# A change to a kernel

A Trainium2 kernel in raw Bass. Each change is traced through the code before it is run; then its result is given, and at the end why.

## The inputs

From the reference program:

~~~python
kernel_name = 'mk_prb_d1_jaxref_r8_17d8d5'
_drawn_inputs = setup_inputs
def setup_inputs(seed: int=0):
    np.random.seed(seed)
    _w = jnp.asarray
    def _L0_attn_setup():
        import jax, jax.numpy as jnp
        import numpy as np
        D_MODEL = 128
        NUM_HEADS = 16
        D_HEAD = 64
        N_CTX = 256
        BATCH = 4
        NEG_INF = -10000000000.0
        key = jax.random.key(seed)
        k1, k2, k3, k4, k5 = jax.random.split(key, 5)
        s = 1.0 / np.sqrt(D_MODEL).astype(np.float32)
        x = jax.random.normal(k1, (BATCH, N_CTX, D_MODEL), dtype=jnp.float32)
        W_K = jax.random.normal(k2, (NUM_HEADS, D_HEAD, D_MODEL), dtype=jnp.float32) * s
        W_Q = jax.random.normal(k3, (NUM_HEADS, D_HEAD, D_MODEL), dtype=jnp.float32) * s
        W_V = jax.random.normal(k4, (NUM_HEADS, D_HEAD, D_MODEL), dtype=jnp.float32) * s
        W_O = jax.random.normal(k5, (D_MODEL, NUM_HEADS * D_HEAD), dtype=jnp.float32) * s
        return {'x': x, 'W_K': W_K, 'W_Q': W_Q, 'W_V': W_V, 'W_O': W_O}
    _L0_attn_in = _L0_attn_setup()
    def _L0_ffn_setup():
        import jax, jax.numpy as jnp
        import numpy as np
        NUM_EXPERTS_TOTAL = 9
        TOP_K = 2
        key = jax.random.key(seed)
        k0, k1, k2, k3, k4 = jax.random.split(key, 5)
        B, S, H, I = (2, 256, 128, 352)
        E = NUM_EXPERTS_TOTAL
        x = jax.random.normal(k0, (B, S, H), dtype=jnp.float32)
        Wr = jax.random.normal(k1, (H, E), dtype=jnp.float32) * 0.02
        Wg = jax.random.normal(k2, (E, H, I), dtype=jnp.float32) * 0.02
        Wu = jax.random.normal(k3, (E, H, I), dtype=jnp.float32) * 0.02
        Wd = jax.random.normal(k4, (E, I, H), dtype=jnp.float32) * 0.02
        return {'x': x, 'Wr': Wr, 'Wg': Wg, 'Wu': Wu, 'Wd': Wd}
    _L0_ffn_in = _L0_ffn_setup()
    _d = {'L0_attn_x': _L0_attn_in['x'], 'L0_attn_W_K': _L0_attn_in['W_K'], 'L0_attn_W_Q': _L0_attn_in['W_Q'], 'L0_attn_W_V': _L0_attn_in['W_V'], 'L0_attn_W_O': _L0_attn_in['W_O'], 'L0_ffn_Wr': _L0_ffn_in['Wr'], 'L0_ffn_Wg': _L0_ffn_in['Wg'], 'L0_ffn_Wu': _L0_ffn_in['Wu'], 'L0_ffn_Wd': _L0_ffn_in['Wd']}
    _x0 = _d['L0_attn_x']
    _d['L0_attn_x'] = jax.random.normal(jax.random.fold_in(jax.random.key(seed), 1), (2, 1024, 128), dtype=_x0.dtype)
    del _x0
    return _d
def setup_inputs(seed=0):
    import zlib
    import numpy as np
    out = dict(_drawn_inputs(seed))
    spreads = {}
    factors = {'L0_ffn_Wr': 8.0, 'L0_ffn_Wg': 8.0, 'L0_ffn_Wu': 8.0, 'L0_ffn_Wd': 8.0}
    for name, (base, spread) in spreads.items():
        noise = np.random.default_rng([zlib.crc32(name.encode()), seed]).standard_normal(out[name].shape)
        drawn = base * np.exp(spread * noise) if base else spread * noise
        out[name] = jnp.asarray(drawn.astype(out[name].dtype))
    for name, factor in factors.items():
        out[name] = (out[name] * factor).astype(out[name].dtype)
    return out
~~~

## The kernel

This version passes the check below. Parts that the changes do not touch are left out, as marked.

~~~python
from contextlib import ExitStack
import concourse.bass as bass
from concourse import mybir
ALU = mybir.AluOpType
ACT = mybir.ActivationFunctionType
AX_X = mybir.AxisListType.X
F32 = mybir.dt.float32
F32R = mybir.dt.float32r
BF16 = mybir.dt.bfloat16
F16 = mybir.dt.float16
I32 = mybir.dt.int32
P = 128
# ... lines 13 to 26 left out
):
    BATCH, S, D = x.shape
    HEADS, DH, _ = W_K.shape
    E, _, I = Wg.shape
    T = BATCH * S
    TT = T // P
    QT = S // P
    BLK = 512
    TB = T // BLK
    TPB = BLK // P
    QB = S // BLK
    PAIRS = HEADS // 2
    MT = -(-I // P)
    IP = MT * P
    ILAST = I - (MT - 1) * P
    assert D == P and 2 * DH == P and BATCH == 2 and S == 1024 and MT == 3 and E % 3 == 0
    x_tiles = x.rearrange("b (t p) d -> p (b t) d", p=P)
    out_tiles = out.rearrange("b (t p) d -> p (b t) d", p=P)
    w_pairs = [w.rearrange("(a two) h d -> a (two h) d", two=2) for w in (W_Q, W_K, W_V)]
    SUBS = (2 * T + E * (P - 1)) // P
    xn_dram = nc.dram_tensor("xn_dram", [T, D], F32).ap()
    y_dram = nc.dram_tensor("y_dram", [SUBS * P, D], F32).ap()
    def wait(eng, sem, value):
        if value > 0:
            eng.wait_ge(sem, value)
    with ExitStack() as ctx:
        def sb(name, shape, dt=F32, stack=None):
            return (stack or ctx).enter_context(nc.sbuf_tensor(name, shape, dt))
        def psum(name, shape):
            return ctx.enter_context(nc.psum_tensor(name, shape, F32))
        def sem(name):
            return ctx.enter_context(nc.semaphore(name))
        ps_big = psum("ps_big", [P, 2, 2 * BLK])
        ps_mid = psum("ps_mid", [P, 2, BLK])
        ps_z = psum("ps_z", [P, BLK])
        ps_misc = psum("ps_misc", [P, BLK])
        xT_hi = sb("xT_hi", [P, T], F32R)
        xT_lo = sb("xT_lo", [P, T], F32R)
        res = sb("res", [P, TT, D])
        early = ExitStack()
        xT = sb("xT", [P, T], stack=early)
        early.close()
        early = ExitStack()
        row_hot = sb("row_hot", [P, P, 2 * TT], F16, early)
        early.close()
# ... lines 72 to 74 left out
        causal_bf = sb("causal_bf", [P, P], BF16)
        eps_col = sb("eps_col", [P, 1])
        unused = sb("unused", [P, 3])
        raw_qkv = sb("raw_qkv", [P, 3, D])
        raw_o = sb("raw_o", [P, P])
        early = ExitStack()
# ... lines 81 to 86 stand in the diff
        def q_stack(b):
            return [sb(f"q_st{b}{h}", [P, S], F32R) for h in range(2)]
        def k_stack(b):
            return [sb(f"k_st{b}{h}", [P, 2, S], F32R) for h in range(2)]
        def v_stack(b):
            return sb(f"v_st{b}", [P, QT, 2, 2, DH], F32R)
        w_hi = sb("w_hi", [P, 3, P], F32R)
        w_lo = sb("w_lo", [P, 3, P], F32R)
        q_parts = sb("q_parts", [P, 2, S], F32R)
        k_parts = sb("k_parts", [P, 2, S], F32R)
        early = ExitStack()
        xn = sb("xn", [P, TT, D], stack=early)
        early.close()
        early = ExitStack()
        sub_hot = sb("sub_hot", [P, SUBS, 2 * TT], F16, early)
        early.close()
        part_raw = [sb(f"part_raw{j}", [P, BLK]) for j in range(2)]
        vT = sb("vT", [P, S])
        v_st = [v_stack(0)]
        early = ExitStack()
        raw_gu = [sb(f"raw_gu{j}", [P, 2, I], stack=early) for j in range(5)]
        raw_d = [sb(f"raw_d{j}", [P, MT, D], stack=early) for j in range(5)]
        early.close()
# ... lines 110 to 113 left out
        moe = ExitStack()
        stats = sb("stats", [P, TT, 6], stack=moe)
        meanvar = sb("meanvar", [P, TT, 2], stack=moe)
        std = sb("std", [P, TT], stack=moe)
        rstd = sb("rstd", [P, TT], stack=moe)
        wr_sb = sb("wr_sb", [P, E], stack=moe)
        rank = sb("rank", [P, TT, E], stack=moe)
        logit = sb("logit", [P, TT, E], stack=moe)
        prob = sb("prob", [P, TT, E], stack=moe)
        left = sb("left", [P, TT, E], stack=moe)
        pick = sb("pick", [P, 2, TT, E], stack=moe)
        vote = sb("vote", [P, TT, E], stack=moe)
        vote_bf = sb("vote_bf", [P, TT, E], BF16, moe)
        top = sb("top", [P, 4, TT], stack=moe)
        cw = sb("cw", [P, TT, E], stack=moe)
        before_bf = sb("before_bf", [P, P], BF16, moe)
        ones_bf = sb("ones_bf", [P, P], BF16, moe)
        sub_nof = sb("sub_nof", [P, SUBS], stack=moe)
        step_no = sb("step_no", [P, TT], stack=moe)
        tok_no = sb("tok_no", [P, 2 * TT], F16, moe)
        not_after = sb("not_after", [P, E, E], stack=moe)
        many = sb("many", [P, E, TT], stack=moe)
        subs = sb("subs", [P, E], stack=moe)
        sums = sb("sums", [P, E, E], stack=moe)
        sub_end = sb("sub_end", [P, E], stack=moe)
        first = sb("first", [P, E], stack=moe)
        place = sb("place", [P, TT, E], stack=moe)
        picked = sb("picked", [P, 2, TT, E], stack=moe)
        posf = sb("posf", [P, 2, TT], stack=moe)
# ... lines 143 to 146 left out
        ended = sb("ended", [P, SUBS, E], stack=moe)
        expf = sb("expf", [P, SUBS], stack=moe)
        exp_i = sb("exp_i", [P, SUBS], I32, moe)
        tok_i = sb("tok_i", [P, SUBS], I32, moe)
        gu_w = sb("gu_w", [P, E, 4 * I], F32R, moe)
        d_w = sb("d_w", [P, E, MT * 2 * D], F32R, moe)
# ... lines 153 to 158 stand in the diff
        early.close()
# ... lines 160 to 165 stand in the diff
        q_st.append(q_stack(1))
        k_st.append(k_stack(1))
        v_st.append(v_stack(1))
        probs = [sb(f"probs{j}", [P, S]) for j in range(4)]
        AREA = 2 * (QT + 2)
        pT_hi = sb("pT_hi", [P, 1 + 2 * AREA, P], F32R)
        pT_lo = sb("pT_lo", [P, 1 + 2 * AREA, P], F32R)
        z_sum = [sb(f"z_sum{j}", [P, BLK]) for j in range(QB)]
        z_hi = [sb(f"z_hi{j}", [P, BLK], F32R) for j in range(QB)]
# ... lines 175 to 181 stand in the diff
        exp_ready = sem("exp_ready"); tok_summed = sem("tok_summed"); tok_ready = sem("tok_ready"); pos_ready = sem("pos_ready")
        xg_in = [sem(f"xg_in{j}") for j in range(4)]
        xgT_ready = sem("xgT_ready"); xghi_done = sem("xghi_done"); xglo_done = sem("xglo_done")
        hT_ready = sem("hT_ready"); hThi_done = sem("hThi_done"); hTlo_done = sem("hTlo_done")
        y_done = sem("y_done"); y_out = [sem(f"y_out{j}") for j in range(4)]
        yg_in = [sem(f"yg_in{j}") for j in range(4)]; res_done = sem("res_done"); pool_step = sem("pool_step")
        const_made = sem("const_made"); pool_order = sem("pool_order"); dve_order = sem("dve_order")
        var_done = sem("var_done"); std_done = sem("std_done"); xn_done = sem("xn_done")
        xT_ready = sem("xT_ready"); xT_copied = sem("xT_copied"); xhi_done = sem("xhi_done"); xlo_done = sem("xlo_done")
        logit_ready = sem("logit_ready"); shifted = sem("shifted"); exped = sem("exped")
        cw_done = sem("cw_done"); weighed = sem("weighed")
        whi_done = sem("whi_done"); wlo_pool = sem("wlo_pool"); wlo_dve = sem("wlo_dve")
        gate_ready = sem("gate_ready"); up_ready = sem("up_ready"); silu_done = sem("silu_done")
        hid_done = sem("hid_done"); down_done = sem("down_done")
        pads_zero = sem("pads_zero"); down_zero = sem("down_zero")
        proj_filled = sem("proj_filled"); proj_copied = sem("proj_copied"); proj_split = sem("proj_split")
        part_rounded = sem("part_rounded"); pool_split = sem("pool_split")
        stacked = {name: sem(f"stacked_{name}") for name in ("q0", "q1", "k0", "k1")}
        s_ready = sem("s_ready"); max_done = sem("max_done"); exp_done = sem("exp_done")
        rden_done = sem("rden_done"); normed = sem("normed")
        t_ready = sem("t_ready"); pT_copied = sem("pT_copied"); pT_split = sem("pT_split")
        pv_done = sem("pv_done"); z_moved = sem("z_moved"); z_summed = sem("z_summed")
        zhi_done = sem("zhi_done"); zlo_done = sem("zlo_done")
        o_ready = sem("o_ready"); o_added = sem("o_added")
        acc_turned = sem("acc_turned"); out_made = sem("out_made")
        z_bank = [ps_z[:, :], ps_big[:, 1, BLK:2 * BLK]]
# ... lines 208 to 214 stand in the diff
            return wlo_dve, DVE_LO.index((e, part)) + 1
        def rows_of(t, e, part):
            return t[:, e, part * 2 * I:(part + 1) * 2 * I]
        def down_of(e, part, rows=slice(0, P), tiles=slice(0, MT - 1)):
            return d_w[rows, e, :].rearrange("p (m two d) -> p m two d", m=MT, two=2)[:, tiles, part, :]
# ... lines 220 to 227 left out
        FIRST_BANK = {"wqkv": ps_z[:, :], "q0": xT_bank[0], "q1": xT_bank[1], "k0": xT_bank[2], "k1": xT_bank[3],
                      "v0": ps_z[:, :], "v1": ps_mid[:, 0, :], "t0": ps_z[:, :], "t1": ps_mid[:, 0, :]}
# ... lines 230 to 256 left out
        def steps(table, p):
            for b in range(2):
                for kind, arg, off in table:
                    up, half = divmod(b + off, 2)
                    name = arg if kind in "MC" else ""
                    live = name not in ("wo", "wqkv") or name == ("wo", "wqkv")[half]
                    at = 2 * (p + up) + half
                    live = live and 0 <= at < 2 * PAIRS
                    if at == 2 * PAIRS - 1 and name and name[0] != "o":
# ... lines 266 to 326 left out
        def _(sp):
# ... lines 328 to 331 left out
            def load_expert(e):
                j = e % RAWS
                if e >= RAWS:
                    sp.wait_ge(*lo_done(e - RAWS, "g"))
                    sp.wait_ge(*lo_done(e - RAWS, "d"))
                sp.dma_start(raw_gu[j][:, 0, :], Wg[e]).then_inc(raw_in[j], 16)
                sp.dma_start(raw_gu[j][:, 1, :], Wu[e]).then_inc(raw_in[j], 16)
                wd = Wd[e]
                sp.dma_start(raw_d[j][:, 0:MT - 1, :], wd[0:(MT - 1) * P].rearrange("(m r) c -> r m c", r=P)).then_inc(raw_in[j], 16)
                sp.dma_start(raw_d[j][0:ILAST, MT - 1, :], wd[(MT - 1) * P:I]).then_inc(raw_in[j], 16)
# ... lines 342 to 346 left out
            def stack_part(b, name, h, half):
                cols = slice(int(name[1]) * BLK, (int(name[1]) + 1) * BLK)
                rows, dst = slice(DH * h, DH * (h + 1)), slice(DH * half, DH * (half + 1))
                if name[0] == "q":
                    sp.dma_start(q_st[b][h][dst, cols].bitcast(F32), q_parts[rows, half, cols].bitcast(F32)).then_inc(stacked[name], 16)
                else:
                    sp.dma_start(k_st[b][h][dst, :, cols].bitcast(F32), k_parts[rows, :, cols].bitcast(F32)).then_inc(stacked[name], 16)
            def stack(p, b):
                before, made = (p, 0) if b == 1 else (p - 1, 1)
                for name in MISC_ORDER:
                    if name[0] not in "qk":
                        continue
                    wait(sp, *part_done(before, made, name))
                    for h in range(2):
# ... lines 361 to 374 stand in the diff
            sp.wait_ge(wlo_dve, len(DVE_LO))
            first = [(name, h, half) for name in ("q0", "q1", "k0", "k1") for h in range(2) for half in range(2)]
            for n in range(SUBS):
                sp.wait_ge(y_done, n + 1)
                sp.dma_start(y_dram[n * P:(n + 1) * P, :], y_sb[n % 4][:]).then_inc(y_out[n % 4], 16)
                if n < len(first):
                    stack_part(0, *first[n])
            def iteration(p, last):
                if not last:
                    wait(sp, proj_filled, proj_count(p - 1, 1, "wqkv"))
                    load_qkv(p + 1)
                stack(p, 1)
                if not last:
                    wait(sp, proj_filled, proj_count(p, 0, "wo"))
                    load_o(p + 1)
                    stack(p + 1, 0)
# ... lines 391 to 398 left out
        def _(pool):
# ... lines 400 to 412 left out
            pool.affine_select(out=before_bf[:], in_=before_bf[:], compare_op=ALU.is_ge, fill=1.0, base=0,
                               pattern=[[-1, P]], channel_multiplier=1).then_inc(const_made, 1)
            pool.affine_select(out=not_after[:], in_=not_after[:], compare_op=ALU.is_ge, fill=1.0, base=-1,
                               pattern=[[-1, E], [1, E]], channel_multiplier=0).then_inc(const_made, 1)
            pool.memset(ones_bf[:], 1.0).then_inc(const_made, 1)
# ... lines 418 to 425 stand in the diff
            pool.iota(step_no[:], [[P, TT]], base=0, channel_multiplier=0, allow_small_or_imprecise_dtypes=True)
            pool.iota(tok_no[:], [[0, 2], [P, TT]], base=0, channel_multiplier=1, allow_small_or_imprecise_dtypes=True).then_inc(const_made, 2)
            def split_weights(e, part):
                j = e % RAWS
                if part == "g":
                    pool.wait_ge(whi_done, 3 * e + 1)
                    pool.tensor_tensor(rows_of(gu_w, e, 1), raw_gu[j][:].rearrange("p a c -> p (a c)"),
                                       rows_of(gu_w, e, 0).bitcast(F32), ALU.subtract).then_inc(wlo_pool, 1)
                else:
                    pool.wait_ge(whi_done, 3 * e + 3)
                    pool.tensor_tensor(down_of(e, 1), raw_d[j][:, 0:MT - 1, :], down_of(e, 0).bitcast(F32), ALU.subtract)
                    last = slice(MT - 1, MT)
                    pool.tensor_tensor(down_of(e, 1, slice(0, ILAST), last), raw_d[j][0:ILAST, last, :],
                                       down_of(e, 0, slice(0, ILAST), last).bitcast(F32), ALU.subtract).then_inc(wlo_pool, 1)
            pool.wait_ge(xn_done, TT)
            split_weights(0, "g")
            pool.wait_ge(voted, 1)
            split_weights(0, "d")
            split_weights(1, "g")
            split_weights(1, "d")
            pool.wait_ge(exp_ready, 1)
            split_weights(2, "g")
            split_weights(2, "d")
            pool.wait_ge(tok_ready, 1)
            pool.wait_ge(xn_out, 16 * TB)
            for n in range(SUBS):
                wait(pool, xgT_ready, n - 3)
                pool.indirect_dma_start(xg[n % 4][:], None, xn_dram, bass.IndirectOffsetOnAxis(tok_i[:, n:n + 1], 0)).then_inc(xg_in[n % 4], 16)
            pool.memset(acc[:], 0.0).then_inc(acc_zero, 1)
            pool.wait_ge(down_done, SUBS)
            pool.memset(pT_hi[:, 0, :].bitcast(F32), 0.0)
            pool.memset(pT_lo[:, 0, :].bitcast(F32), 0.0).then_inc(pads_zero, 1)
            def fetch_y(p, k):
                t = 2 * p + k % 2
                pool.indirect_dma_start(yg[k][:], None, y_dram, bass.IndirectOffsetOnAxis(pos_i[:, k // 2, t:t + 1], 0)).then_inc(yg_in[k], 16)
            def add_y(p, k):
                c, t = k // 2, 2 * p + k % 2
                pool.wait_ge(yg_in[k], 16 * (p + 1))
                pool.tensor_tensor(yg[k][:], yg[k][:], w_tok[:, c, t:t + 1].to_broadcast([P, D]), ALU.mult).then_inc(pool_step, 1)
                pool.wait_ge(pool_step, 4 * p + k + 1)
                pool.tensor_tensor(res[:, t, :], res[:, t, :], yg[k][:], ALU.add).then_inc(res_done, 1)
# ... lines 467 to 497 left out
            for p in range(-1, PAIRS + 1):
                if p == 0:
                    for j in range(4):
                        pool.wait_ge(y_out[j], 16 * (SUBS // 4))
# ... lines 502 to 505 left out
        def _(act):
            def split_expert(e, gate_up=True, down=True):
                j = e % RAWS
                act.wait_ge(raw_in[j], 64 * (e // RAWS + 1))
# ... lines 510 to 514 left out
            def round_gate_up(e, j):
                nc.scalar.activation(rows_of(gu_w, e, 0), raw_gu[j][:].rearrange("p a c -> p (a c)"), ACT.Copy).then_inc(whi_done, 1)
            def round_down(e, j):
                nc.scalar.activation(down_of(e, 0), raw_d[j][:, 0:MT - 1, :], ACT.Copy).then_inc(whi_done, 1)
                last = slice(MT - 1, MT)
                nc.scalar.activation(down_of(e, 0, slice(0, ILAST), last), raw_d[j][0:ILAST, last, :], ACT.Copy).then_inc(whi_done, 1)
            def copy_proj(p, b, name, bank=ps_misc[:, :]):
# ... lines 522 to 530 left out
                elif name[0] in POOLED and p >= 0:
                    c = int(name[1])
                    wait(act, pool_split, pooled_count(p, b, name) - 2)
# ... lines 534 to 578 left out
            def round_x(n):
                act.wait_ge(xgT_ready, n + 1)
                wait(act, up_ready, n - 1)
                nc.scalar.activation(xg_hi[n % 2][:], ps_misc[:, 0:P], ACT.Copy).then_inc(xghi_done, 1)
            def gate(n):
                act.wait_ge(gate_ready, n + 1)
                wait(act, hid_done, n - 1)
                nc.scalar.activation(silu[n % 2][:], ps_big[:, n % 2, 0:I], ACT.Silu).then_inc(silu_done, 1)
            def round_h(n):
                act.wait_ge(hT_ready, n + 1)
                wait(act, down_done, n - 1)
                nc.scalar.activation(hT_hi[n % 2][:], ps_mid[:, n % 2, 0:IP], ACT.Copy).then_inc(hThi_done, 1)
# ... lines 591 to 599 left out
            def exp(p, n):
# ... lines 601 to 604 left out
                else:
                    wait(act, t_ready, group_count(p - 1, n - 4 + 2 * UPH))
                nc.scalar.activation(probs[n % 4][:, 0:width], ps_big[:, n % 2, off:off + width], ACT.Exp,
                                     bias=neg_max[:, n:n + 1], accum_out=den[:, n:n + 1]).then_inc(exp_done, 1)
            def copy_probs(p, n, g):
                i, job = UNITS[n % UPH][1], job_of(n)
                if n % 4 == 0 and g == 0:
                    wait(act, pv_done, pv_count(p, n // UPH, job - 3))
# ... lines 613 to 620 left out
            def move_z(p, b, z):
# ... lines 622 to 624 left out
                wait(act, zlo_done, zl_count(p, b, j) - 2)
                nc.scalar.activation(z_sum[j][DH * h:DH * (h + 1), :], z_bank[z % 2][other, :], ACT.Copy).then_inc(z_moved, 1)
            def copy_z(p, b, j):
                act.wait_ge(z_summed, z_count(p, b, 3 - j))
                wait(act, o_ready, o_count(p, b, j) - 2)
                nc.scalar.activation(z_hi[j][:], z_sum[j][:], ACT.Copy).then_inc(zhi_done, 1)
            preload(ACT.Exp, 2)
            act.wait_ge(down_done, SUBS)
# ... lines 633 to 650 left out
        def _(dve):
# ... lines 652 to 684 left out
            nc.vector.memset(d_w[:, :, (MT - 1) * 2 * D:MT * 2 * D].bitcast(F32), 0.0).then_inc(down_zero, 1)
# ... lines 686 to 704 left out
            def split_weights(e, part):
                j = e % RAWS
                if part == "g":
                    dve.wait_ge(whi_done, 3 * e + 1)
                    nc.vector.tensor_tensor(rows_of(gu_w, e, 1), raw_gu[j][:].rearrange("p a c -> p (a c)"),
                                            rows_of(gu_w, e, 0).bitcast(F32), ALU.subtract).then_inc(wlo_dve, 1)
                else:
                    dve.wait_ge(whi_done, 3 * e + 3)
                    nc.vector.tensor_tensor(down_of(e, 1), raw_d[j][:, 0:MT - 1, :], down_of(e, 0).bitcast(F32), ALU.subtract)
                    last = slice(MT - 1, MT)
                    nc.vector.tensor_tensor(down_of(e, 1, slice(0, ILAST), last), raw_d[j][0:ILAST, last, :],
                                            down_of(e, 0, slice(0, ILAST), last).bitcast(F32), ALU.subtract).then_inc(wlo_dve, 1)
# ... lines 717 to 737 left out
            nc.vector.tensor_tensor(vote_bf[:], pick[:, 0], pick[:, 1], ALU.add).then_inc(voted, 1)
# ... lines 739 to 750 left out
            then(nc.vector.tensor_reduce(posf[:], picked[:], AX_X, ALU.add))
# ... lines 752 to 758 left out
            then(nc.vector.tensor_tensor(sub_hot[:], sub_h[:].unsqueeze(1).to_broadcast([P, SUBS, 2 * TT]), sub_no[:], ALU.is_equal))
            nc.vector.tensor_tensor(sub_hot[:], sub_hot[:], tok_no[:].unsqueeze(1).to_broadcast([P, SUBS, 2 * TT]), ALU.mult).then_inc(sub_scaled, 1)
            nc.vector.tensor_tensor(row_hot[:], row_h[:].unsqueeze(1).to_broadcast([P, P, 2 * TT]), row_no[:], ALU.is_equal).then_inc(row_ready, 1)
            then(nc.vector.tensor_tensor(ended[:], sub_end[:].unsqueeze(1).to_broadcast([P, SUBS, E]),
                                         sub_nof[:].unsqueeze(2).to_broadcast([P, SUBS, E]), ALU.is_le))
            then(nc.vector.tensor_reduce(expf[:], ended[:], AX_X, ALU.add))
# ... lines 765 to 768 left out
            nc.vector.tensor_copy(tok_i[:], ps_mid[:, 1, 0:SUBS]).then_inc(tok_ready, 1)
            for e, part in DVE_LO[:8]:
                split_weights(e, part)
            def weigh(step):
                if step == 0:
                    nc.vector.tensor_tensor(vote[:], pick[:, 0], pick[:, 1], ALU.add).then_inc(weighed, 1)
                if step == 1:
                    dve.wait_ge(exped, 1)
                    dve.wait_ge(weighed, 1)
                    nc.vector.tensor_tensor(left[:], vote[:], prob[:], ALU.mult).then_inc(weighed, 1)
                if step == 2:
                    dve.wait_ge(weighed, 2)
                    nc.vector.tensor_reduce(top[:, 3, :], left[:], AX_X, ALU.add).then_inc(weighed, 1)
                if step == 3:
                    dve.wait_ge(weighed, 3)
                    nc.vector.reciprocal(top[:, 2, :], top[:, 3, :]).then_inc(weighed, 1)
                if step == 4:
                    dve.wait_ge(weighed, 4)
                    nc.vector.tensor_tensor(cw[:], left[:], spread(top[:, 2, :]), ALU.mult).then_inc(weighed, 1)
                if step == 5:
                    dve.wait_ge(weighed, 5)
                    nc.vector.tensor_tensor(picked[:], cw[:].unsqueeze(1).to_broadcast([P, 2, TT, E]), pick[:], ALU.mult).then_inc(weighed, 1)
                if step == 6:
                    dve.wait_ge(weighed, 6)
                    nc.vector.tensor_reduce(w_tok[:], picked[:], AX_X, ALU.add).then_inc(cw_done, 1)
            def split_x(n):
                dve.wait_ge(xghi_done, n + 1)
                nc.vector.tensor_tensor(xg_lo[n % 2][:], ps_misc[:, 0:P], xg_hi[n % 2][:].bitcast(F32), ALU.subtract).then_inc(xglo_done, 1)
            def hidden(n):
                dve.wait_ge(silu_done, n + 1)
                dve.wait_ge(up_ready, n + 1)
                wait(dve, hT_ready, n - 1)
                nc.vector.tensor_tensor(hid[n % 2][:, 0:I], ps_big[:, n % 2, BLK:BLK + I], silu[n % 2][:], ALU.mult).then_inc(hid_done, 1)
# ... lines 802 to 831 stand in the diff
            def split_probs(p, n, g):
                i, job = UNITS[n % UPH][1], job_of(n)
                count = group_count(p, n) - i // TPB + g
                tiles = min(TPB, i + 1 - g * TPB)
                bank = group_bank(n, g)
                dve.wait_ge(pT_copied, count)
                t = pT_tile(job, g * TPB, i % 2)
                at = slice(t, t + 2 * tiles - 1, 2)
                nc.vector.tensor_tensor(pT_lo[:, at, :], ps_mid[:, bank, 0:tiles * P].rearrange("p (t q) -> p t q", t=tiles),
                                        pT_hi[:, at, :].bitcast(F32), ALU.subtract).then_inc(pT_split, 1)
            def sum_z(p, b, z):
# ... lines 843 to 845 left out
                nc.vector.tensor_tensor(z_sum[j][rows, :], z_bank[z % 2][rows, :], z_sum[j][rows, :], ALU.add).then_inc(z_summed, 1)
            def add_o(p, b, j):
                dve.wait_ge(o_ready, o_count(p, b, j))
                blk = slice(b * S + j * BLK, b * S + (j + 1) * BLK)
                nc.vector.tensor_tensor(acc[:, blk], ps_misc[:, :], acc[:, blk], ALU.add).then_inc(o_added, 1)
            def add_x(b, j):
# ... lines 852 to 855 left out
                nc.vector.tensor_tensor(res[:, tiles, :], ps_misc[:, :].rearrange("p (t d) -> p t d", t=TPB),
                                        res[:, tiles, :], ALU.add).then_inc(out_made, 1)
            def iteration(p):
                for kind, arg, at, b, live in steps(DVE_ORDER, p):
                    if kind == "C" and not live and (at, b) == (PAIRS - 1, 1):
                        for j in TURN_AT.get(arg, []):
# ... lines 862 to 868 stand in the diff
                    if kind == "L":
                        k, g = arg.split(".")
                        split_probs(at, b * UPH + int(k), int(g))
                    if kind == "Z":
                        sum_z(at, b, int(arg))
                    if kind == "C" and arg[0] == "o":
                        add_o(at, b, int(arg[1]))
                    if kind == "C" and arg[0] != "o":
                        split_proj(at, b, arg)
# ... lines 878 to 884 left out
        def _(pe):
            def product(dst, w, m, start=True, stop=True):
                nc.tensor.matmul(dst, w[0], m[0], start=start, stop=False, skip_group_check=True)
                nc.tensor.matmul(dst, w[1], m[0], start=False, stop=False, skip_group_check=True)
                return nc.tensor.matmul(dst, w[0], m[1], start=False, stop=stop, skip_group_check=True)
            def fill_proj(name, half_next, bank=ps_misc[:, :]):
# ... lines 891 to 895 left out
                elif name[0] in "qkv":
                    m, c = "qkv".index(name[0]), int(name[1])
                    blk = slice(half_next * S + c * BLK, half_next * S + (c + 1) * BLK)
# ... lines 899 to 904 left out
            def keep_warm(dst, count):
                for _ in range(count):
                    nc.tensor.matmul(dst, w_hi[:, 0, :], xT_hi[:, 0:BLK], start=True, stop=True, skip_group_check=True)
            pe.wait_ge(const_made, 3)
            for _ in range(64):
                nc.tensor.matmul(ps_mid[:, 1, 0:P], ident_bf[:], ident_bf[:], start=True, stop=True, skip_group_check=True)
# ... lines 911 to 929 left out
            for name in PROJ_FIRST[1:]:
                if name == "t0":
                    pe.wait_ge(proj_copied, 7)
                if name == "k1":
                    pe.wait_ge(voted, 1)
                    counts = ps_mid[:, 1, 0:(TT + 1) * E]
                    nc.tensor.matmul(counts[:, 0:TT * E], before_bf[:], vote_bf[:].rearrange("p t e -> p (t e)"), start=True, stop=False, skip_group_check=True)
                    for t in range(TT):
                        ins = nc.tensor.matmul(counts[:, (t + 1) * E:].rearrange("p (t e) -> p t e", e=E), ones_bf[:],
                                               vote_bf[:, t:t + 1, :].to_broadcast([P, TT - t, E]), start=False, stop=t == TT - 1, skip_group_check=True)
                    ins.then_inc(counted, 1)
                fill_proj(name, 0, FIRST_BANK[name])
            keep_warm(ps_misc[:, :], 14)
            pe.wait_ge(sub_scaled, 1)
            pe.wait_ge(row_ready, 1)
            for t in range(2 * TT):
                ins = nc.tensor.matmul(ps_mid[:, 1, 0:SUBS], row_hot[:, :, t], sub_hot[:, :, t], start=t == 0, stop=t == 2 * TT - 1, skip_group_check=True)
# ... lines 947 to 950 left out
            keep_warm(ps_z[:, :], 12)
            def turn_x(n):
                pe.wait_ge(xg_in[n % 4], 16 * (n // 4 + 1))
                wait(pe, xglo_done, n)
                nc.tensor.transpose(ps_misc[:, 0:P], xg[n % 4][:], ident[:]).then_inc(xgT_ready, 1)
            def gate_up(n):
                v = pe.value_load(exp_i[0:1, n:n + 1], min_val=0, max_val=E - 1)
                def w(k):
                    return gu_w[:, bass.ds(v, 1), k * I:(k + 1) * I].rearrange("p a c -> p (a c)")
                pe.wait_ge(xglo_done, n + 1)
                wait(pe, hid_done, n - 1)
                for k, done in ((0, gate_ready), (1, up_ready)):
                    dst = ps_big[:, n % 2, k * BLK:k * BLK + I]
                    nc.tensor.matmul(dst, xg_hi[n % 2][:], w(2 + k), start=True, stop=False, skip_group_check=True)
                    nc.tensor.matmul(dst, xg_hi[n % 2][:], w(k), start=False, stop=False, skip_group_check=True)
                    nc.tensor.matmul(dst, xg_lo[n % 2][:], w(k), start=False, stop=True, skip_group_check=True).then_inc(done, 1)
                return v
            def turn_h(n):
                pe.wait_ge(hid_done, n + 1)
                wait(pe, hTlo_done, n - 1)
                for mt in range(MT):
                    cols = slice(mt * P, (mt + 1) * P)
                    ins = nc.tensor.transpose(ps_mid[:, n % 2, cols], hid[n % 2][:, cols], ident[:])
                ins.then_inc(hT_ready, 1)
            def down(n, v):
# ... lines 976 to 1004 stand in the diff
                for c in range(i // TPB + 1):
                    if n % UPH == 0:
                        pe.wait_ge(stacked[f"k{c}"], 64 * (2 * p + half + 1))
                        pe.wait_ge(stacked[f"q{c}"], 64 * (2 * p + half + 1))
                wait(pe, exp_done, unit_count(p, n) - 2)
                off, width, parts = score_cols(i)
                diag = off + width - P
                w = q_st[half][h][:, i * P:(i + 1) * P]
                for c0, c1 in parts:
                    masked = c0 <= diag < c1
                    if masked:
                        nc.tensor.matmul(ps_big[:, n % 2, diag:diag + P], ident_bf[:], causal_bf[:],
                                         start=True, stop=False, skip_group_check=True)
                    for part in range(2):
# ... lines 1019 to 1024 stand in the diff
                    pe.wait_ge(normed, unit_count(p, n))
                count = group_count(p, n) - i // TPB + g
                bank = group_bank(n, g)
                wait(pe, pT_split, count - 2)
                for c in range(min(TPB, i + 1 - g * TPB)):
# ... lines 1030 to 1032 left out
            def probs_v(p, b, job, k0, k1):
                h, m = JOBS[job]
                if k0 == 0:
                    pe.wait_ge(pT_split, group_count(p, b * UPH + last_unit(job)))
                    if job % 4 < 2:
                        wait(pe, z_summed, z_count(p, b, 2 * (job // 4) + job % 2) - 2)
# ... lines 1039 to 1043 left out
                for kt in range(k0, k1):
                    t = pT_tile(job, kt, 0)
                    at = slice(t, t + 2) if kt < tiles - 1 else slice(0, t + 2, t + 1)
                    w = v_st[b][:, kt, h, :, :].rearrange("p a c -> p (a c)")
                    nc.tensor.matmul(dst, w, pT_hi[:, at, :], start=kt == 0, stop=False, skip_group_check=True)
                    ins = nc.tensor.matmul(dst, w, pT_lo[:, at, :], start=False, stop=kt == tiles - 1, skip_group_check=True)
# ... lines 1050 to 1052 left out
            def misc_free():
                if last_misc:
                    s, value = last_misc.pop()
                    wait(pe, s, value)
# ... lines 1057 to 1068 left out
            def output(p, b, j):
# ... lines 1070 to 1073 left out
                product(ps_misc[:, :], (wo_hi[:], wo_lo[:]), (z_hi[j][:], z_lo[j][:])).then_inc(o_ready, 1)
                last_misc.append((o_added, o_count(p, b, j)))
            def turn_sum(b, j):
                misc_free()
                pe.wait_ge(o_added, o_count(PAIRS - 1, b, j))
                for t in range(TPB):
                    cols = slice(b * S + j * BLK + t * P, b * S + j * BLK + (t + 1) * P)
# ... lines 1081 to 1087 stand in the diff
                    if kind == "M" and not live and (at, b) == (PAIRS - 1, 1):
                        for j in TURN_AT.get(arg, []):
# ... lines 1090 to 1096 stand in the diff
                        turn_probs(at, b * UPH + int(k), int(g))
                    if kind == "V":
                        job, piece = arg.split(".")
                        probs_v(at, b, int(job), *PIECES[2 * JOBS[int(job)][1] + 2][int(piece)])
                    if kind == "M" and arg[0] == "o":
                        output(at, b, int(arg[1]))
# ... lines 1103 to 1108 stand in the diff
            for j in OUTS:
                turn_sum(1, j)
_INS = ["L0_attn_x", "L0_attn_W_K", "L0_attn_W_Q", "L0_attn_W_V", "L0_attn_W_O",
        "L0_ffn_Wr", "L0_ffn_Wg", "L0_ffn_Wu", "L0_ffn_Wd"]
_OUTS = [((2, 1024, 128), "float32")]
def kernel(**inputs):
# ... lines 1115 to 1120 left out
    for name in _INS:
        a = _np.ascontiguousarray(inputs[name])
        arrays[f"in_{name}_dram"] = a
        args.append(nc.dram_tensor(f"in_{name}_dram", a.shape, _mybir.dt.from_np(a.dtype), kind="ExternalInput").ap())
    for i, (shape, dtype) in enumerate(_OUTS):
        dt = _mybir.dt.from_np(_np.dtype(dtype))
        args.append(nc.dram_tensor(f"out_{i}_dram", shape, dt, kind="ExternalOutput").ap())
# ... lines 1128 to 1131 left out
~~~

## The check

Each version is built for the chip and then run in the instruction-level simulator with its race detector on. The run must end, and the outputs must be finite and agree with the reference within bounds. A version can fail by a data race, a semaphore race, a deadlock, NaN or inf, wrong values, a read of memory that it has not written, or a refusal by the build. The simulator fills memory that was never written with NaN and refuses most reads of bytes that still belong to an earlier tile.

## Change 1, to the kernel above

~~~diff
--- before.py
+++ after.py
@@ -81,6 +81,9 @@
         sub_no = sb("sub_no", [P, SUBS, 2 * TT], F16, early)
         early.close()
         y_sb = [sb(f"y_sb{j}", [P, D]) for j in range(4)]
+        early = ExitStack()
+        raw_d6 = sb("raw_d6", [P, MT, D], stack=early)
+        early.close()
         yg = [sb(f"yg{j}", [P, D]) for j in range(4)]
         pos_i = sb("pos_i", [P, 2, TT], I32)
         w_tok = sb("w_tok", [P, 2, TT])
@@ -153,6 +156,9 @@
         xg = [sb(f"xg{j}", [P, D], stack=moe) for j in range(4)]
         xg_hi = [sb(f"xg_hi{j}", [P, P], F32R, moe) for j in range(2)]
         xg_lo = [sb(f"xg_lo{j}", [P, P], F32R, moe) for j in range(2)]
+        early = ExitStack()
+        raw_gu6 = sb("raw_gu6", [P, 2, I], stack=early)
+        early.close()
         hid = [sb(f"hid{j}", [P, IP], stack=moe) for j in range(2)]
         early = ExitStack()
         row_no = sb("row_no", [P, P, 2 * TT], F16, early)
@@ -160,6 +166,8 @@
         silu = [sb(f"silu{j}", [P, I], stack=moe) for j in range(2)]
         hT_hi = [sb(f"hT_hi{j}", [P, IP], F32R, moe) for j in range(2)]
         hT_lo = [sb(f"hT_lo{j}", [P, IP], F32R, moe) for j in range(2)]
+        raw_gu += [sb("raw_gu5", [P, 2, I], stack=moe), raw_gu6]
+        raw_d += [sb("raw_d5", [P, MT, D], stack=moe), raw_d6]
         moe.close()
         wo_hi = sb("wo_hi", [P, D], F32R)
         wo_lo = sb("wo_lo", [P, D], F32R)
@@ -175,7 +183,7 @@
         z_lo = [sb(f"z_lo{j}", [P, BLK], F32R) for j in range(QB)]
         x_in = [sem(f"x_in{g}") for g in range(TB)]; xn_out = sem("xn_out")
         wr_in = sem("wr_in"); qkv_in = sem("qkv_in"); o_in = sem("o_in")
-        raw_in = [sem(f"raw_in{j}") for j in range(5)]
+        raw_in = [sem(f"raw_in{j}") for j in range(7)]
         out_sent = sem("out_sent")
         acc_zero = sem("acc_zero"); voted = sem("voted"); counted = sem("counted")
         sub_ready = sem("sub_ready"); sub_scaled = sem("sub_scaled"); row_ready = sem("row_ready")
@@ -208,7 +216,9 @@
         xT_bank = [ps_big[:, g // 2, (g % 2) * BLK:(g % 2 + 1) * BLK] for g in range(TB)]
         POOL_LO = [(e, part) for e in range(3) for part in "gd"]
         DVE_LO = [(3, "g"), (3, "d"), (4, "g"), (4, "d"), (5, "g"), (6, "g"), (7, "g"), (8, "g"), (5, "d"), (6, "d"), (7, "d"), (8, "d")]
-        RAWS = 5
+        RAWS = 7
+        def y_bank(n):
+            return ps_misc if n == SUBS - 1 else ps_z
         def lo_done(e, part):
             if (e, part) in POOL_LO:
                 return wlo_pool, POOL_LO.index((e, part)) + 1
@@ -361,14 +371,14 @@
                         for half in range(2):
                             stack_part(b, name, h, half)
             load_qkv(0)
-            for e in range(RAWS):
+            for e in range(5):
                 load_expert(e)
             load_o(0)
             for g in range(TB):
                 sp.wait_ge(xn_done, (g + 1) * TPB)
                 tiles = slice(g * TPB, (g + 1) * TPB)
                 sp.dma_start(xn_dram.rearrange("(t p) d -> p t d", p=P)[:, tiles, :], xn[:, tiles, :]).then_inc(xn_out, 16)
-            for e in range(RAWS, E):
+            for e in range(5, E):
                 load_expert(e)
             sp.wait_ge(tok_summed, 1)
             sp.wait_ge(wlo_pool, len(POOL_LO))
@@ -418,8 +428,6 @@
             for e in range(E):
                 last = pool.memset(rank[:, :, e], float(E - e))
             last.then_inc(const_made, 1)
-            for j in range(2):
-                pool.memset(hid[j][:, I:IP], 0.0)
             pool.iota(row_no[:], [[1, P], [0, 2 * TT]], base=0, channel_multiplier=0, allow_small_or_imprecise_dtypes=True)
             pool.iota(sub_no[:], [[1, SUBS], [0, 2 * TT]], base=0, channel_multiplier=0, allow_small_or_imprecise_dtypes=True)
             pool.iota(sub_nof[:], [[1, SUBS]], base=0, channel_multiplier=0, allow_small_or_imprecise_dtypes=True)
@@ -802,30 +810,37 @@
             def split_h(n):
                 dve.wait_ge(hThi_done, n + 1)
                 nc.vector.tensor_tensor(hT_lo[n % 2][:], ps_mid[:, n % 2, 0:IP], hT_hi[n % 2][:].bitcast(F32), ALU.subtract).then_inc(hTlo_done, 1)
-            def sum_y(n):
-                dve.wait_ge(down_done, n + 1)
-                wait(dve, y_out[n % 4], 16 * (n // 4))
-                nc.vector.tensor_reduce(y_sb[n % 4][:], ps_z[:, 0:2 * D].rearrange("p (two d) -> p d two", two=2), AX_X, ALU.add).then_inc(y_done, 1)
-            split_x(0)
-            split_x(1)
-            for e, part in DVE_LO[8:]:
-                split_weights(e, part)
-            for n in range(SUBS + 2):
-                if n < SUBS:
-                    hidden(n)
-                if n + 2 < SUBS:
-                    split_x(n + 2)
-                if 1 <= n <= SUBS:
-                    split_h(n - 1)
-                if n >= 2:
-                    sum_y(n - 2)
-                weigh(n - 6)
-            dve.wait_ge(acc_zero, 1)
             def row_max(p, n):
                 off, width, _ = score_cols(UNITS[n % UPH][1])
                 dve.wait_ge(s_ready, unit_count(p, n))
                 nc.vector.tensor_reduce(neg_max[:, n:n + 1], ps_big[:, n % 2, off:off + width], AX_X, ALU.max,
                                         negate=True).then_inc(max_done, 1)
+            def sum_y(n):
+                dve.wait_ge(down_done, n + 1)
+                wait(dve, y_out[n % 4], 16 * (n // 4))
+                nc.vector.tensor_reduce(y_sb[n % 4][:], y_bank(n)[:, 0:2 * D].rearrange("p (two d) -> p d two", two=2), AX_X, ALU.add).then_inc(y_done, 1)
+            for j in range(2):
+                nc.vector.memset(hid[j][:, I:IP], 0.0)
+            split_x(0)
+            split_x(1)
+            for e, part in DVE_LO[8:10]:
+                split_weights(e, part)
+            for n in range(SUBS + 2):
+                if n < SUBS:
+                    hidden(n)
+                if n == 0:
+                    for e, part in DVE_LO[10:]:
+                        split_weights(e, part)
+                if n + 2 < SUBS:
+                    split_x(n + 2)
+                if 1 <= n <= SUBS:
+                    split_h(n - 1)
+                if n == SUBS:
+                    row_max(0, 0)
+                if n >= 2:
+                    sum_y(n - 2)
+                weigh(n - 6)
+            dve.wait_ge(acc_zero, 1)
             def recip(p, n):
                 dve.wait_ge(exp_done, unit_count(p, n))
                 nc.vector.reciprocal(rden[:, n:n + 1], den[:, n:n + 1]).then_inc(rden_done, 1)
@@ -862,7 +877,7 @@
                             add_x(0, j)
                     if not live:
                         continue
-                    if kind == "X":
+                    if kind == "X" and (at, b, arg) != (0, 0, "0"):
                         row_max(at, b * UPH + int(arg))
                     if kind == "R":
                         recip(at, b * UPH + int(arg))
@@ -976,29 +991,14 @@
                 pe.wait_ge(hTlo_done, n + 1)
                 if n == 0:
                     pe.wait_ge(*lo_done(E - 1, "d"))
-                wait(pe, y_done, n)
+                if n < SUBS - 1:
+                    wait(pe, y_done, n)
                 for mt in range(MT):
                     cols = slice(mt * P, (mt + 1) * P)
                     w = d_w[:, bass.ds(v, 1), mt * 2 * D:(mt + 1) * 2 * D].rearrange("p a c -> p (a c)")
-                    nc.tensor.matmul(ps_z[:, 0:2 * D], hT_hi[n % 2][:, cols], w, start=mt == 0, stop=False, skip_group_check=True)
-                    ins = nc.tensor.matmul(ps_z[:, 0:2 * D], hT_lo[n % 2][:, cols], w, start=False, stop=mt == MT - 1, skip_group_check=True)
+                    nc.tensor.matmul(y_bank(n)[:, 0:2 * D], hT_hi[n % 2][:, cols], w, start=mt == 0, stop=False, skip_group_check=True)
+                    ins = nc.tensor.matmul(y_bank(n)[:, 0:2 * D], hT_lo[n % 2][:, cols], w, start=False, stop=mt == MT - 1, skip_group_check=True)
                 ins.then_inc(down_done, 1)
-            turn_x(0)
-            turn_x(1)
-            keep_warm(ps_z[:, :], 10)
-            pe.wait_ge(wlo_pool, len(POOL_LO))
-            pe.wait_ge(*lo_done(E - 1, "g"))
-            loaded = {}
-            for n in range(SUBS + 2):
-                if n < SUBS:
-                    loaded[n] = gate_up(n)
-                if n + 2 < SUBS:
-                    turn_x(n + 2)
-                if 1 <= n <= SUBS:
-                    turn_h(n - 1)
-                if n >= 2:
-                    down(n - 2, loaded.pop(n - 2))
-            pe.wait_ge(y_done, SUBS)
             def scores(p, n):
                 half, (h, i) = n // UPH, UNITS[n % UPH]
                 seen = {u[1] // TPB for u in UNITS[:n % UPH]}
@@ -1019,6 +1019,23 @@
                         ins = nc.tensor.matmul(ps_big[:, n % 2, c0:c1], w, k_st[half][h][:, part, c0 - off:c1 - off],
                                                start=part == 0 and not masked, stop=part == 1, skip_group_check=True)
                 ins.then_inc(s_ready, 1)
+            turn_x(0)
+            turn_x(1)
+            keep_warm(ps_z[:, :], 10)
+            pe.wait_ge(wlo_pool, len(POOL_LO))
+            pe.wait_ge(*lo_done(E - 1, "g"))
+            loaded = {}
+            for n in range(SUBS + 2):
+                if n < SUBS:
+                    loaded[n] = gate_up(n)
+                if n + 2 < SUBS:
+                    turn_x(n + 2)
+                if 1 <= n <= SUBS:
+                    turn_h(n - 1)
+                if n == SUBS:
+                    scores(0, 0)
+                if n >= 2:
+                    down(n - 2, loaded.pop(n - 2))
             def turn_probs(p, n, g):
                 i = UNITS[n % UPH][1]
                 if g == 0:
@@ -1081,7 +1098,6 @@
                     ins = nc.tensor.transpose(ps_misc[:, t * P:(t + 1) * P], acc[:, cols], ident[:])
                 ins.then_inc(acc_turned, 1)
                 last_misc.append((out_made, turn_count(b, j)))
-            pe.wait_ge(pads_zero, 1)
             def iteration(p):
                 last_misc[:] = [bank_read(at, b, arg) for kind, arg, at, b, live in steps(PE_ORDER, p - 1) if kind == "M" and live][-1:]
                 for kind, arg, at, b, live in steps(PE_ORDER, p):
@@ -1090,7 +1106,7 @@
                             turn_sum(0, j)
                     if not live:
                         continue
-                    if kind == "S":
+                    if kind == "S" and (at, b, arg) != (0, 0, "0"):
                         scores(at, b * UPH + int(arg))
                     if kind == "T":
                         k, g = arg.split(".")
@@ -1103,6 +1119,9 @@
                     if kind == "M" and arg[0] != "o":
                         project(at, b, arg)
             for p in range(-1, PAIRS + 1):
+                if p == 0:
+                    pe.wait_ge(pads_zero, 1)
+                    pe.wait_ge(y_done, SUBS)
                 iteration(p)
             for j in TURN_LATE:
                 turn_sum(0, j)
~~~

### Trace

1. The hunks in order.
   - `raw_d6`, [P, 3, 128] fp32, is placed after `y_sb` and released before `yg`.
   - `raw_gu6`, [P, 2, 352] fp32, is placed after `xg_lo` and released before `hid`.
   - `raw_gu5` and `raw_d5` are added at the end of the `moe` stack.
   - `raw_in` has 7 entries and `RAWS` is 7. `y_bank` sends subtile 39 to `ps_misc`.
   - SP loads experts 0 to 4, stores `xn`, then loads 5 to 8.
   - Pool loses the two pad memsets of `hid`.
   - DVE gets those memsets, a reordered `DVE_LO` tail, and `row_max(0, 0)` at n == SUBS.
   - The loop on X skips (0, 0, "0").
   - `down` uses `y_bank` and drops a wait for the last subtile.
   - PE issues `scores(0, 0)` at n == SUBS and skips it later. Its waits on `pads_zero` and `y_done` move to p == 0.

2. Sizes. T = 2048, TT = 16, E = 9, so SUBS = (4096 + 1143) // 128 = 40. Semaphore `raw_in[j]` is awaited at `64 * (e // RAWS + 1)`. Expert 6 has j = 6 and needs 64, from four DMAs of 16 each. Experts 7 and 8 use j = 0 and 1 and need 128. These counts agree.

3. Placement of `raw_d6`. The kernel overlays memory by closing a stack and allocating again.
   - `sub_no = sb("sub_no", [P, SUBS, 2 * TT], F16, early)` takes 40 * 32 * 2 = 2560 bytes. It is closed, and call its start 0.
   - `y_sb` takes 4 * 512 = 2048 bytes, at 0 to 2048.
   - `raw_d6` takes 3 * 128 * 4 = 1536 bytes, at 2048 to 3584.
   - `sub_no` reaches 2560, so its last 512 bytes are `raw_d6[:, 0, :]`.
   - Those bytes are `sub_no` rows 32 to 39, each row being 64 bytes.
   - Before the change those bytes were shared only with `yg[0]`, which is written late.

4. Is the load into `raw_d6` held until `sub_no` has been read?
   - The writer of `sub_no` is Pool's `pool.iota(sub_no[:], ...)`.
   - Its reader is DVE's `then(nc.vector.tensor_tensor(sub_hot[:], ..., sub_no[:], ALU.is_equal))`.
   - The new writer is `sp.dma_start(raw_d[j][:, 0:MT - 1, :], ...)` with e = 6, j = 6.
   - The guard in `load_expert` is `if e >= RAWS:` around two `lo_done` waits. With 6 < 7 it waits for nothing.
   - The preceding SP waits are `sp.wait_ge(xn_done, (g + 1) * TPB)`, up to 16.
   - Load 5 is also unguarded now, since 5 < 7.
   So the DMA issues once `xn` is normalised.

5. Could `xn_done` = 16 imply that the reader is finished? The reader needs `sub_h`, which comes from `posf`, from `picked`, and from PE's vote counts after `voted`. Those need logits computed from the normalised `xn`. The read of `sub_no` therefore comes well after `xn_done` reaches 16, and nothing in SP's printed path waits for `sub_scaled`, `tok_ready` or similar. `sp.wait_ge(tok_summed, 1)` stands after all expert loads. `load_expert` and its calling loop are printed whole, so no unseen wait sits inside them. The DMA write and the DVE read of the same 512 bytes are unordered.

6. Consequence if the DMA lands first: `sub_no` rows 32 to 39 hold fp32 weights read as fp16. `sub_hot` for those subtiles is then wrong, and so are the `tok_i` values built from it. The detector should meet the unordered pair at the DMA or the read, before any output is compared.

7. Placement of `raw_gu6`.
   - It is 2816 bytes over `hid`, 2 * 1536 = 3072. It stays short of `row_no`, which starts after `hid`.
   - The pad of `hid[0]` is bytes 1408 to 1536, inside `raw_gu6`.
   - The new DVE memset follows `DVE_LO[:8]`, which includes (6, "g"). That split waits for `whi_done` 19, so ACT's read is over too.
   - Dropping Pool's early memset removes the clash. The pads are filled before `hidden(0)` on the same queue, and `turn_h` waits for `hid_done`.
   This overlay holds.

8. `raw_gu5` and `raw_d5`. `row_no` is 128 * 32 * 2 = 8192 bytes. `silu` with `hT_hi` and `hT_lo` is 2816 + 3072 + 3072 = 8960. The new tiles start beyond `row_no`, so there is no second clash here. The full space total cannot be formed because declarations are left out.

9. `raw_d6` against `yg[0..2]`. DVE's split (6, "d") precedes `sum_y`, and Pool waits for `y_out` before p = 0. The late side is closed; only the early side with `sub_no` is open.

10. DVE's tail. `DVE_LO[8:10]` is (5, "d"), (6, "d"). `hidden(0)` runs next, then (7, "d"), (8, "d"). PE's `gate_up(0)` waits only for index 8, the "g" of expert 8, so `hidden(0)` is fed. `down(0)` waits for all 12, which DVE reaches before `split_h(0)`. No cycle appears.

11. `scores(0, 0)` writes `ps_big[:, 0, ...]` after `turn_h(39)`, which waited for `hid_done` 40, so both big slots are drained. `stacked` q0, k0, q1 and k1 each need 64. SP sends four DMAs per name within the first 16 stores, long before. `row_max(0, 0)` waits for `s_ready`. The order is consistent.

12. Last subtile in `ps_misc`. `gate_up(39)` waited for `xglo_done` 40, so the bank is free for `down(39)`. Its reader is `sum_y(39)`. PE's `y_done` wait is now at p == 0, while `iteration(-1)` runs first and may project into `ps_misc`. Whether an M step is live there, and what it awaits, lies in lines left out, so this remains a second, weaker suspicion.

13. Weighing. The overlap of `raw_d6` with the tail of `sub_no` follows from printed sizes and a guard that is false for e = 6. It exists on every schedule and comes early. The possible `ps_misc` clash comes later and has the same kind. Wrong subtile tables would follow from the first. The forecast is a reported data race between SP's load of expert 6's down weights and accesses to `sub_no`.

Verdict before the run: it fails with a data race (chance of passing: 6 in 100).

### Result

The version failed with a data race.

~~~text
RaceCondition: Single-core race (core 0)
WRITE(raw_d6) without proper synchronization with prior op WRITE(sub_no) which is Pool instruction #28, but this WRITE is only synchronized with Pool instructions through #10. The current op is SDMA packets on HWDGE queue of SP (qSPDynamicHW) engines 0,1,2,3,4,5,6,7,8,9,10,11,12,13,14,15 (#39 on engine 0).
Prior Instruction I-594 :  PL Iota out=[dt.float16@sub_no_set:[[1280, 128], [1, 1280]]] pattern=[[1, 40], [0, 32]] base=0 channel_multiplier=0 
Current Instruction I-95 :  SP DMACopy out=[dt.float32@raw_d6_set:[[384, 128], [128, 2], [1, 128]]] in=[dt.float32@in_L0_ffn_Wd_dram_set+270336:[[128, 128], [16384, 2], [1, 128]]] queue=qSPDynamicHW mode=Copy oob_is_err=True cce_op=AluOpType.bypass single_packet=False ant_dge_precooked=True  update:S[raw_in6]+=16
~~~

## Trying a fix

Steps 3 to 5 found it: I-95, SP's `raw_d6` load, meets Pool's iota #28 on `sub_no`; its clock stops at Pool #10. The repair must end the overlap: with `yg[0]` placed first, `raw_d6` starts at 2560, where `sub_no` ends, and needs no wait.

~~~diff
--- before.py
+++ after.py
@@ -82,8 +82,9 @@
         early.close()
         y_sb = [sb(f"y_sb{j}", [P, D]) for j in range(4)]
+        yg = [sb("yg0", [P, D])]
         early = ExitStack()
         raw_d6 = sb("raw_d6", [P, MT, D], stack=early)
         early.close()
-        yg = [sb(f"yg{j}", [P, D]) for j in range(4)]
+        yg += [sb(f"yg{j}", [P, D]) for j in range(1, 4)]
         pos_i = sb("pos_i", [P, 2, TT], I32)
         w_tok = sb("w_tok", [P, 2, TT])
~~~

`raw_d6` takes bytes 2560 to 4096, exactly those of `yg[1]` to `yg[3]`, so the space total stays. Those tiles are likely fetched only after Pool's `y_out` waits, which follow the split of (6, "d"). No wait is added, so no new cycle arises. The remaining risk is step 12: a live projection in `iteration(-1)` could write `ps_misc` before `sum_y(39)` reads it. That seems less likely than a pass. Chance of passing: 83 in 100.

The patched version failed with a data race.

~~~text
RaceCondition: Single-core race (core 0)
WRITE(hid0) without proper synchronization with prior op READ(raw_gu6) which is DVE instruction #105, but this WRITE is only synchronized with DVE instructions through #92.
Prior Instruction I-4476 : DVE TensorTensor wait:S[whi_done]>=19 out=[dt.float32r@gu_w_set+9152:[[12672, 128], [1, 704]]] in=[dt.float32@raw_gu6_set:[[704, 128], [1, 704]], dt.float32@gu_w_set+8448:[[12672, 128], [1, 704]]] op=AluOpType.subtract  update:S[wlo_dve]++1
Current Instruction I-4481 : DVE Memset out=[dt.float32@hid0_set+352:[[384, 128], [1, 32]]] mode=Const constant=0 
~~~

### A second try, on top of the first

The first fault is gone: `raw_d6` and `sub_no` no longer meet, and a second one shows. DVE's memset I-4481 writes elements 352 to 383 of `hid0`, its bytes 1408 to 1536. `raw_gu6` covers the first 2816 bytes from that start. DVE #105, the split (6, "g"), reads them, and the memset is covered only through #92. Step 7 relied on that split's `whi_done` 19, which orders ACT's read, and on DVE's queue, which the detector does not accept for this overwrite. Change 1 set it off by placing `raw_gu6` over `hid` and the memsets on DVE. The repair needs a wait for that split's own completion: (6, "g") is sixth in `DVE_LO`, so `wlo_dve` must reach 6. Before the loop, one wait covers both memsets and `hidden`.

~~~diff
--- before.py
+++ after.py
@@ -821,4 +821,5 @@
                 wait(dve, y_out[n % 4], 16 * (n // 4))
                 nc.vector.tensor_reduce(y_sb[n % 4][:], y_bank(n)[:, 0:2 * D].rearrange("p (two d) -> p d two", two=2), AX_X, ALU.add).then_inc(y_done, 1)
+            dve.wait_ge(*lo_done(6, "g"))
             for j in range(2):
                 nc.vector.memset(hid[j][:, I:IP], 0.0)
~~~

`lo_done(6, "g")` gives `wlo_dve` and 6. The six increments come from `DVE_LO[:8]`, queued earlier on DVE, so the wait cannot block on later work, and it orders the pad memsets and every `hidden` write after the read of `raw_gu6`. What remains is step 12's `ps_misc` question and orders in lines left out; a pass seems likelier. Chance of passing: 82 in 100.

The patched version passed the check.

The pass confirms both patches together: moving `yg0` removed the `sub_no` race in the first run, and the wait then cleared the `hid0` race. The patched version was not run on a chip. Both faults are cured. The ring keeps its seven entries, but `raw_d6` now lies over `yg[1]` to `yg[3]` and no longer over `sub_no`. The wait adds more order than needed for `hid1`'s pad, which lies past `raw_gu6`. The first try's fetch order for `yg[1]` to `yg[3]` rests on left-out lines. Its sentence that the repair "must end the overlap" is too strict: a wait for `sub_scaled` before SP's load of expert 6 would have ordered that load instead. That was not run.

## Why change 1 failed

Outside pairs of PE's matmuls and transposes, two accesses to shared bytes by different instructions, at least one of them a write, need a recorded order, as both messages show. Before the change `sub_no`'s tail met only late fetches, and the pads met no raw weights. On the first fault a chip would be exposed too: a DMA landing before the iota would lose weights, and one between the iota and DVE's read would corrupt the subtile table. Neither was run. Second rule: in this check, DVE's queue order alone does not order its overwrite after its read. Whether a chip would meet this second fault is not shown: the splits (7, "g") and (8, "g") stand between the read and the memset in DVE's queue.

The trace in hindsight. Steps 3 to 5 decided the first fault. The checker paired the load with the iota's write; step 5 stressed DVE's read, and step 6 covered only a damaged `sub_no`, not weights overwritten by the iota.

Step 7 is false in "This overlay holds": it closed on ACT's read and did not ask what completes DVE's own (6, "g") read before the `hid` memset. The `sub_no` race hid this until the first patch.

Step 10 is false in "waits only for index 8": PE also waits for `wlo_pool` 6 and, in `gate_up(0)`, `xglo_done` 1. Both are met earlier, so no cycle follows.

Step 5's chain to `sub_h` and step 12's doubt rest on left-out lines. The patched version keeps the `ps_misc` arrangement, so the simulator did not object to it.

To carry over. When tiles are laid over released memory, as for a deeper buffer ring, add up the byte ranges against every earlier and later tenant. For each load that the larger ring count leaves unguarded, find the wait that orders it after the earlier tenant's writes and reads. For each later write over the new tile, find the wait that covers every read of that tile, even a read on the same engine.
